# A change to a kernel

A Trainium2 kernel in Tile for eight cores. Each change is traced through the code before it is run; then its result is given, and at the end why.

## The inputs

From the reference program:

~~~python
kernel_name = 'mk_cond_resid_d4_seqx_r8_66fecd'
~~~

The reference program's inputs, by name, type and shape, before any split over the cores:

~~~text
x: bfloat16 [64, 32, 256]
cond_2048: bfloat16 [64, 256]
L0_cond_ada_w: bfloat16 [256, 1536]
L0_cond_ada_b: bfloat16 [1536]
L0_cond_qkv_w: bfloat16 [256, 6144]
L0_cond_qkv_b: bfloat16 [6144]
L0_cond_out_w: bfloat16 [2048, 256]
L0_cond_out_b: bfloat16 [256]
L0_cond_ffn_w1: bfloat16 [256, 1024]
L0_cond_ffn_b1: bfloat16 [1024]
L0_cond_ffn_w2: bfloat16 [1024, 256]
L0_cond_ffn_b2: bfloat16 [256]
L1_cond_W_ih: bfloat16 [256, 768]
L1_cond_W_hh: bfloat16 [256, 768]
L1_cond_b_ih: bfloat16 [768]
L1_cond_b_hh: bfloat16 [768]
L2_cond_rms_weight: bfloat16 [256]
L2_cond_Wk: bfloat16 [256, 256]
L2_cond_Wo: bfloat16 [256, 256]
L2_cond_ln_gamma: bfloat16 [256]
L2_cond_ln_beta: bfloat16 [256]
L3_cond_coupling: bfloat16 [256, 256]
L3_cond_bias: bfloat16 [256]
~~~

## The kernel

This version passes the check below. Parts that the changes do not touch are left out, as marked.

~~~python
import math
import concourse.bass as bass
import concourse.tile as tile
from concourse import mybir
from concourse.masks import make_identity
F32 = mybir.dt.float32
BF16 = mybir.dt.bfloat16
ACT = mybir.ActivationFunctionType
ALU = mybir.AluOpType
AX = mybir.AxisListType
PE, DVE, ACTE, POOL = (mybir.EngineType.PE, mybir.EngineType.DVE, mybir.EngineType.Activation, mybir.EngineType.Pool)
DT = 0.01
A1 = 0.5 * DT
EPS_FHN = 0.08
ALPHA = 0.7
BETA = 0.8
CLAMP = 20.0
SHIFT = ALPHA / BETA
KAPPA = 0.5 * DT * EPS_FHN
A_ADA, A_QKV, A_OWN, A_END = 0, 12, 60, 76
R_OUT, R_F2, R_RMS, R_GAM, R_BET, R_L3B, R_C1, R_END = 0, 2, 4, 6, 8, 10, 12, 14
def input_shard_spec():
    return {"x": (("core_a", "core_b", "hbm"), None, None)}
def kernel(tc, ins, outs):
# ... lines 25 to 27 left out
    with tc.sbuf_pool(name="const", bufs=1) as cp, tc.sbuf_pool(name="work", bufs=2) as wp:
        ident = cp.tile([128, 128], BF16, name="ident")
        make_identity(nc, ident[:])
        rowsA = cp.tile([A_END, 128], BF16, name="rowsA")
        rowsB = cp.tile([R_END, 128], BF16, name="rowsB")
        x_tok = cp.tile([128, 2, 256], BF16, name="x_tok")
# ... lines 34 to 38 left out
        ada_w1 = cp.tile([128, 2, 512], BF16, name="ada_w1")
        nc.sync.dma_start(out=ada_w1[:], in_=asrc[:, :, 0:512])
        qkv_w = [cp.tile([128, 2, 3, 512], BF16, name=f"qkv_w{i}") for i in range(4)]
# ... lines 42 to 45 left out
        ada_w2 = cp.tile([128, 2, 1024], BF16, name="ada_w2")
# ... lines 47 to 51 left out
        b1row = cp.tile([1, 1024], BF16, name="b1row")
        nc.sync.dma_start(out=b1row[:], in_=ins["L0_cond_ffn_b1"][:].unsqueeze(0))
        brz = cp.tile([2, 512], BF16, name="brz")
        bn = cp.tile([1, 2, 256], BF16, name="bn")
# ... lines 56 to 58 left out
        wnat = cp.tile([128, 3, 2, 256], BF16, name="wnat")
        for j, key in enumerate(("L2_cond_Wk", "L2_cond_Wo", "L3_cond_coupling")):
            nc.sync.dma_start(out=wnat[:, j], in_=ins[key][:, :].rearrange("(k p) m -> p k m", p=128))
        out_w = cp.tile([128, 16, 256], BF16, name="out_w")
        nc.sync.dma_start(out=out_w[:], in_=ins["L0_cond_out_w"][:, :].rearrange("(h p) m -> p h m", p=128))
        w1 = cp.tile([128, 2, 1024], BF16, name="w1")
        nc.sync.dma_start(out=w1[:], in_=ins["L0_cond_ffn_w1"][:, :].rearrange("(k p) m -> p k m", p=128))
        w2 = cp.tile([128, 8, 256], BF16, name="w2")
        nc.sync.dma_start(out=w2[:], in_=ins["L0_cond_ffn_w2"][:, :].rearrange("(k p) m -> p k m", p=128))
        wih = cp.tile([128, 2, 768], BF16, name="wih")
        nc.sync.dma_start(out=wih[:], in_=ins["L1_cond_W_ih"][:, :].rearrange("(k p) m -> p k m", p=128))
        whh = cp.tile([128, 2, 768], BF16, name="whh")
        nc.sync.dma_start(out=whh[:], in_=ins["L1_cond_W_hh"][:, :].rearrange("(k p) m -> p k m", p=128))
        ones = cp.tile([128, 128], BF16, name="ones")
        nc.vector.memset(ones[:], 1.0)
        eps6 = cp.tile([128, 1], F32, name="eps6")
        nc.vector.memset(eps6[:], 1e-6)
        junk = cp.tile([128, 4], F32, name="junk")
        VA = cp.tile([128, A_END], F32, name="VA")
        V = cp.tile([128, R_END], F32, name="V")
        ada1 = cp.tile([128, 4, 8], F32, name="ada1")
        ada2 = cp.tile([128, 8, 8], F32, name="ada2")
        x1s = cp.tile([128, 2, 8, 32], F32, name="x1s")
        x1b = cp.tile([128, 2, 256], BF16, name="x1b")
        x2s = cp.tile([128, 2, 8, 32], F32, name="x2s")
        cown = VA[:, A_OWN:A_OWN + 16].rearrange("p (b c) -> p c b", c=2)
        def mm(o, l, r, start, stop):
            nc.tensor.matmul(o, l, r, start=start, stop=stop, skip_group_check=True)
        with tc.psum_pool(name="ps0", bufs=4) as pp, tc.psum_pool(name="ps0b", bufs=1) as pb, tc.sbuf_pool(name="l1", bufs=1) as gp, \
                tc.sbuf_pool(name="lw", bufs=3) as lw, tc.sbuf_pool(name="l0", bufs=1) as lp:
            def bank(dt=F32, n=512):
                return pp.tile([128, n], dt, name="bank", tag="bank")
# ... lines 91 to 93 left out
            xn = lp.tile([128, 2, 256], BF16, name="xn")
            mv = lp.tile([128, 2, 2], F32, name="mv")
            for g in range(2):
                st = wp.tile([128, 6], F32, name="st")
                nc.vector.bn_stats(st[:], x_tok[:, g, :])
                nc.vector.bn_aggr(mv[:, g, :], st[:])
            sd = lp.tile([128, 2], F32, name="sd")
            rstd = lp.tile([128, 2], F32, name="rstd")
# ... lines 102 to 108 left out
            condT = lp.tile([128, 2, 8], BF16, name="condT")
            nc.vector.tensor_copy(condT[:].rearrange("p c b -> p b c"), pv[:, A_OWN:A_OWN + 16].rearrange("p (b c) -> p b c", c=2))
            nc.vector.tensor_copy(VA[:], pv[:, :A_END])
            bvb = lp.tile([128, 16], BF16, name="bvb")
            nc.vector.tensor_copy(bvb[:], pv[:, A_QKV + 32:A_QKV + 48])
            def ada_mm(w, n):
                pa = bank()
                pav = pa[:, :n * 8].rearrange("p (m b) -> p m b", b=8)
                for m in range(n):
                    for k in range(2):
                        mm(pav[:, m, :], w[:, k, m * 128:(m + 1) * 128], condT[:, k, :], k == 0, k == 1)
                return pav
            def bc8(ap, n):
                return ap.unsqueeze(2).broadcast_to([128, n, 8])
            pav = ada_mm(ada_w1, 4)
# ... lines 124 to 129 left out
            x1T = lp.tile([128, 2, 256], BF16, name="x1T")
            b32 = lambda ap: ap.unsqueeze(2).broadcast_to([128, 8, 32])
            t8 = lambda ap: ap.rearrange("p (b t) -> p b t", t=32)
            tmp = [lp.tile([128, 8, 32], F32, name=f"tmp{c}") for c in range(2)]
# ... lines 134 to 139 left out
            attnT = lp.tile([128, 16, 256], BF16, name="attnT")
            xT = lp.tile([128, 2, 256], F32, name="xT")
            sc = 128 ** -0.5
            def project(hg):
                W = qkv_w[hg]
                kT = wp.tile([128, 4, 256], BF16, name="kT")
                qT = wp.tile([128, 4, 256], BF16, name="qT")
                vv = wp.tile([128, 2, 512], BF16, name="vv")
# ... lines 148 to 161 left out
            def project_v(hg, vv):
                for g in range(2):
                    pq = bank()
                    for k in range(2):
                        mm(pq[:], x1T[:, k, g * 128:(g + 1) * 128], qkv_w[hg][:, k, 2, :], k == 0, k == 1)
                    nc.scalar.copy(vv[:, g, :], pq[:])
            def scores(hg, kT, qT):
# ... lines 169 to 175 left out
                mx = wp.tile([128, 8], F32, name="mx")
                nc.vector.tensor_reduce(mx[:], psv, AX.X, ALU.max)
                sh = wp.tile([128, 8, 32], F32, name="sh")
                nc.vector.tensor_tensor(sh[:], psv, mx[:].unsqueeze(2).broadcast_to([128, 8, 32]), ALU.subtract)
                ex = wp.tile([128, 8, 32], F32, name="ex")
                nc.scalar.activation(ex[:], sh[:], ACT.Exp, scale=sc)
                sm = wp.tile([128, 8], F32, name="sm")
                nc.vector.tensor_reduce(sm[:], ex[:], AX.X, ALU.add)
                rs = wp.tile([128, 8], F32, name="rs")
                nc.vector.reciprocal(rs[:], sm[:])
                pr = wp.tile([128, 8, 32], BF16, name="pr")
                nc.vector.tensor_tensor(pr[:], ex[:], rs[:].unsqueeze(2).broadcast_to([128, 8, 32]), ALU.mult)
                pT = wp.tile([128, 256], BF16, name="pT")
                nc.vector.transpose(pT[:], pr[:].rearrange("p n t -> p (n t)"))
                return pT, ex
            def values(hg, vv, pT):
                po = [pb.tile([128, 512], F32, name=f"po{i}", tag=f"po{i}") for i in range(4)]
# ... lines 193 to 204 left out
            def project_out(hg, first, last):
                for g in range(2):
                    for m in range(2):
                        for h in range(4 * hg, 4 * hg + 4):
                            mm(py[:, m * 256 + g * 128:m * 256 + (g + 1) * 128], out_w[:, h, m * 128:(m + 1) * 128], attnT[:, h, g * 128:(g + 1) * 128],
                               first and h == 4 * hg and g == 0 and m == 0, last and h == 15)
            st_ = {}
            for hg in range(4):
# ... lines 213 to 225 left out
                if hg == 3:
# ... lines 227 to 239 left out
                    ob = lp.tile([128, 2], F32, name="ob")
                    nc.vector.tensor_tensor(ob[:], pbv[:, 0:2], V[:, R_OUT:R_OUT + 2], ALU.add)
                    og = lp.tile([128, 2, 8], F32, name="og")
                    nc.vector.tensor_tensor(og[:], ada2[:, 0:2], bc8(ob[:], 2), ALU.mult)
                    og2 = lp.tile([128, 2, 8], F32, name="og2")
                    nc.vector.tensor_tensor(og2[:], ada2[:, 6:8], bc8(V[:, R_F2:R_F2 + 2], 2), ALU.mult)
                    xg = lp.tile([128, 2, 8, 32], F32, name="xg")
                    xg2 = lp.tile([128, 2, 8, 32], F32, name="xg2")
# ... lines 248 to 256 left out
            moff = lp.tile([128, 128], BF16, name="moff")
            nc.gpsimd.memset(moff[:], -1.0 / 256)
            mdiag = lp.tile([128, 128], BF16, name="mdiag")
            nc.gpsimd.tensor_tensor(mdiag[:], ident[:], moff[:], ALU.add)
            def half(ap, g):
                return ap.rearrange("p c (b t) -> p c b t", t=32)[:, :, 4 * g:4 * g + 4]
            def bh(ap, g):
                return ap[:, :, 4 * g:4 * g + 4].unsqueeze(3).broadcast_to([128, 2, 4, 32])
            def flat(t_):
                return t_[:].rearrange("p c b t -> p c (b t)")
            pr_ = pb.tile([128, 32, 2, 8], F32, name="pr_", tag="po0")
            pz_ = pb.tile([128, 32, 2, 8], F32, name="pz_", tag="po1")
            ph_ = [pb.tile([128, 16, 2, 8, 2], F32, name=f"ph{i}", tag=f"po{2 + i}") for i in range(2)]
# ... lines 270 to 280 left out
            wb = pp.tile([128, 512], F32, name="wb", tag="bank")
            def keep_warm(n, src):
                for _ in range(n):
                    mm(wb[:, :256], ones[:], src, True, True)
            keep_warm(6, attnT[:, 15, :])
            hh = [{}, {}]
            for g in range(2):
                d = hh[g]
                t1 = lp.tile([128, 2, 4, 32], F32, name=f"t1_{g}")
                nc.vector.tensor_tensor(t1[:], half(py[:].rearrange("p (c n) -> p c n", c=2), g), bh(ada2[:, 0:2], g), ALU.mult)
                xrb = lp.tile([128, 2, 4, 32], BF16, name=f"xrb{g}")
                nc.vector.tensor_tensor(xrb[:], t1[:], xg[:, :, 4 * g:4 * g + 4], ALU.add)
                xx = lp.tile([128, 2, 4, 32], F32, name=f"xx{g}")
                nc.gpsimd.tensor_tensor(xx[:], t1[:], xg2[:, :, 4 * g:4 * g + 4], ALU.add)
                d.update(t1=t1, xrb=xrb, xx=xx)
            for g in range(2):
# ... lines 297 to 304 left out
                sq = lp.tile([128, 2, 128], BF16, name=f"sq{g}")
                nc.scalar.activation(sq[:], pcv, ACT.Square)
                d.update(pc=pc, sq=sq)
            for g in range(2):
# ... lines 309 to 313 left out
                xs = lp.tile([128, 2, 4, 32], F32, name=f"xs{g}")
                nc.vector.tensor_tensor(xs[:], pc[:, :256].rearrange("p (c b t) -> p c b t", c=2, b=4), bh(ada2[:, 4:6], g), ALU.mult)
                sd2 = lp.tile([128, 1], F32, name=f"sd2{g}")
                nc.scalar.activation(sd2[:], pc[:, 256:257], ACT.Sqrt, bias=eps6[:], scale=1.0 / 256)
                rs2 = lp.tile([128, 1], F32, name=f"rs2{g}")
                nc.vector.reciprocal(rs2[:], sd2[:])
                dg = lp.tile([128, 128], BF16, name=f"dg{g}")
# ... lines 321 to 323 left out
                t2 = lp.tile([128, 2, 4, 32], F32, name=f"t2_{g}")
                nc.vector.tensor_tensor(flat(t2), flat(xs), pc[:, 384:512].unsqueeze(1).broadcast_to([128, 2, 128]), ALU.mult)
                x2T = lp.tile([128, 2, 4, 32], BF16, name=f"x2T{g}")
                nc.vector.tensor_tensor(x2T[:], t2[:], bh(ada2[:, 2:4], g), ALU.add)
                d.update(x2T=x2T)
            for g in range(2):
                d = hh[g]
                gl = lp.tile([128, 8, 128], BF16, name=f"gl{g}")
# ... lines 332 to 341 left out
            for g in range(2):
# ... lines 343 to 347 left out
                t3 = lp.tile([128, 2, 4, 32], F32, name=f"t3_{g}")
# ... lines 349 to 351 left out
            ps_ = [pp.tile([128, 512], F32, name=f"ps{i}", tag="bank") for i in range(2)]
# ... lines 353 to 362 left out
            def scaled(name, src, v, shape):
                t_ = cp.tile(shape, BF16, name=name)
                nc.gpsimd.tensor_scalar(t_[:], src, v, None, ALU.mult)
                return t_
            def quad(name, c1, c3):
                q = cp.tile([128, 16, 4], F32, name=name)
                nc.vector.memset(q[:], 0.0)
                nc.vector.memset(q[:, :, 1], c1)
                nc.vector.memset(q[:, :, 3], c3)
                return q
# ... lines 373 to 379 left out
            WMAX = A1 * (CLAMP ** 3 / 3.0 - CLAMP)
            KB = KAPPA * BETA
            wkT = cp.tile([128, 2, 256], BF16, name="wkT")
            wom = cp.tile([128, 2, 256], BF16, name="wom")
            wC = cp.tile([128, 2, 256], BF16, name="wC")
            wC2 = cp.tile([128, 2, 256], BF16, name="wC2")
            wC3 = cp.tile([128, 2, 256], BF16, name="wC3")
            wC6 = cp.tile([128, 2, 256], BF16, name="wC6")
            mrow = cp.tile([128, 2, 256], BF16, name="mrow")
            for k in range(2):
                nc.gpsimd.tensor_copy(mrow[:, k, k * 128:(k + 1) * 128], mdiag[:])
                nc.gpsimd.tensor_copy(mrow[:, k, (1 - k) * 128:(2 - k) * 128], moff[:])
            qkbc = cp.tile([128, 2, 128], BF16, name="qkbc")
            x2b = cp.tile([128, 2, 8, 32], BF16, name="x2b")
            blk = cp.tile([128, 2, 8, 8], F32, name="blk")
            blkb = cp.tile([128, 2, 8, 8], BF16, name="blkb")
            xb = cp.tile([128, 2, 8, 32], F32, name="xb")
            xe = cp.tile([128, 2, 8, 32], F32, name="xe")
            x3s = cp.tile([128, 2, 8, 32], F32, name="x3s")
            E = cp.tile([128, 2, 8, 32], F32, name="E")
            AE6 = cp.tile([128, 32, 16], F32, name="AE6")
            AE3b = cp.tile([128, 32, 16], BF16, name="AE3b")
            bsh = gp.tile([128, 2], F32, name="bsh")
            c16 = lambda ap: ap.rearrange("p (c b) -> p c b", c=2)
            rz = gp.tile([128, 32], F32, name="rz")
            nz = gp.tile([128, 32], F32, name="nz")
            nc.vector.memset(rz[:], 0.0)
            nc.vector.memset(nz[:], 0.0)
            hb = lw.tile([128, 32], BF16, name="hb")
            hf = lw.tile([128, 32], F32, name="hf")
            nc.vector.tensor_copy(hb[:, 1::2].rearrange("p (c b) -> p c b", c=2), cown)
            nc.vector.tensor_copy(hf[:, 1::2].rearrange("p (c b) -> p c b", c=2), cown)
            def new(name, dt=F32, bufs=None):
                return lw.tile([128, 16], dt, name=name, bufs=bufs) if bufs else lw.tile([128, 16], dt, name=name)
            def d3(ap):
                return ap.unsqueeze(2).broadcast_to([128, ap.shape[1], 3])
            def inj(i, w, src, start=False, which="ts"):
                if "t" in which:
                    mm(tb[i], w[:], src, start, True)
                if "s" in which:
                    mm(sb[i][:, :, 1:4], w[:], d3(src), start, True)
            def couple(i, w, T, which, ms=(0, 1)):
                for m in ms:
                    for k in range(2):
                        l = w[:, k, m * 128:(m + 1) * 128]
                        r = T[:, k * 8:k * 8 + 8]
                        if which == "t":
                            mm(tb[i][:, m * 8:m * 8 + 8], l, r, False, True)
                        else:
                            mm(sb[i][:, m * 8:m * 8 + 8, 1:4], l, d3(r), False, True)
            def tanh(src):
                T = new("T", BF16, 6)
                nc.scalar.activation(T[:], src, ACT.Tanh, scale=third)
                return T
            def scan(src, q):
                w = lw.tile([128, 16, 4], BF16, name="w", bufs=6)
                nc.vector.tensor_tensor_scan(w[:].rearrange("p n w -> p (n w)"), q[:].rearrange("p n w -> p (n w)"), src.rearrange("p n w -> p (n w)"), 0.0, ALU.add, ALU.mult)
                return w
            def clip(name, src, lo, hi, dt=F32):
                o = new(name, dt)
                nc.vector.tensor_scalar(o[:], src, lo, hi, ALU.max, ALU.min)
                return o
            def stt(name, in0, s, in1, dt=F32):
                o = new(name, dt)
                nc.vector.scalar_tensor_tensor(o[:], in0, s, in1, ALU.mult, ALU.add)
                return o
            def ptt(name, a, b, op, dt=F32):
                o = new(name, dt)
                nc.gpsimd.tensor_tensor(o[:], a, b, op)
                return o
            def amul(name, src, v, dt=F32):
                o = new(name, dt)
                nc.scalar.mul(o[:], src, v)
                return o
            man = tc.manual_schedule(engines={PE, DVE, ACTE})
            man.__enter__()
            xc = None
            def centre(th, first):
                for m in range(2):
                    o = xc[m][:, :256].rearrange("p (b t) -> p b t", t=32)[:, :, th * 16:th * 16 + 16]
                    for k in range(2):
                        mm(o, mrow[:, k, m * 128:(m + 1) * 128], x2b[:, k, :, th * 16:th * 16 + 16], first and k == 0, False)
            N = 2
            P_LO, P_HI = 3 * A1 * (-CLAMP - SHIFT), 3 * A1 * (CLAMP - SHIFT)
            tb, sb = [None] * 3, [None] * 3
            def plain(i, pool, tag):
                b_ = pool.tile([128, 512], F32, name=f"TB{i}", tag=tag)
                tb[i] = b_[:, :16]
            def quads(i, pool, tag):
                b_ = pool.tile([128, 512], F32, name=f"SB{i}", tag=tag)
                nc.vector.memset(b_[:, :64], 0.0)
                sb[i] = b_[:, :64].rearrange("p (n w) -> p n w", w=4)
                return b_
            KQ = 2 * KAPPA * A1 / 3.0
            C3 = 1 - KB * (1 - KB)
            def pmuls():
                return [amul(f"pm{i}", P3[:], f) for i, f in enumerate(
                    (2 * C3, 2 * C3 + 2 * third * (2 - KB - (2 + KB) * C3), -(1 - KB), third * (1 - 2 * KB) + 2 * third * C3 * C3))]
            def stage(i, w, T, srcs, order):
                for o in order.split():
                    if o[0] == "c":
                        couple(i, w, T, o[1], (int(o[2]),) if len(o) > 2 else (0, 1))
                    else:
                        m_, src = srcs[o[0]]
                        inj(i, m_, src, which=o[1])
            acc = None
            for t in range(32):
# ... lines 487 to 498 left out
                zz = lw.tile([128, 16, 2], F32, name="zz")
                zt = lw.tile([128, 16], F32, name="zt")
                pzt = pz_[:, t].rearrange("p c b -> p (c b)")
                nc.scalar.activation(zt[:], pzt, ACT.Sigmoid)
                nc.scalar.activation(zz[:, :, 0], pzt, ACT.Sigmoid, scale=-1.0)
                so = ps_[t % 2][:, :32]
                nc.vector.tensor_tensor_scan(so, rz[:], ph_[th][:, tl].rearrange("p c b w -> p (c b w)"), 0.0, ALU.mult, ALU.add)
                nc.vector.tensor_tensor(zz[:, :, 1], zt[:], hf[:, 1::2], ALU.mult)
                nc.scalar.activation(nz[:, 1::2], so[:, 1::2], ACT.Tanh)
                hb = lw.tile([128, 32], BF16, name="hb")
                hf = lw.tile([128, 32], F32, name="hf")
                zzf = zz[:].rearrange("p n w -> p (n w)")
                nc.vector.tensor_tensor_scan(hb[:], nz[:], zzf, 0.0, ALU.mult, ALU.add)
                nc.vector.tensor_tensor_scan(hf[:], nz[:], zzf, 0.0, ALU.mult, ALU.add)
                hv = hf[:, 1::2].rearrange("p (c b) -> p c b", c=2)
                n = t // 4
                nc.gpsimd.tensor_tensor(x2s[:, :, :, t], x1s[:, :, :, t], hv, ALU.add)
                nc.gpsimd.tensor_tensor(x2b[:, :, :, t], x1s[:, :, :, t], hv, ALU.add)
                if t % 4 == 1:
                    acc = lw.tile([128, 2, 8], F32, name="acc")
                    nc.gpsimd.tensor_tensor(acc[:], x2s[:, :, :, t - 1], x2s[:, :, :, t], ALU.add)
                elif t % 4 == 2:
                    acc2 = lw.tile([128, 2, 8], F32, name="acc2")
                    nc.gpsimd.tensor_tensor(acc2[:], acc[:], x2s[:, :, :, t], ALU.add)
                    if t == 30:
                        acc3 = lw.tile([128, 2, 8], F32, name="acc3")
                        nc.gpsimd.tensor_tensor(acc3[:], acc2[:], x1s[:, :, :, 31], ALU.add)
                elif t % 4 == 3 and t < 31:
                    nc.gpsimd.tensor_tensor(blk[:, :, n], acc2[:], x2s[:, :, :, t], ALU.add)
                    nc.gpsimd.tensor_tensor(blkb[:, :, n], acc2[:], x2s[:, :, :, t], ALU.add)
                if t == 1:
                    qr = gp.tile([128, 2], BF16, name="qr")
                    nc.vector.tensor_tensor(qr[:], V[:, R_C1:R_C1 + 2], V[:, R_RMS:R_RMS + 2], ALU.mult)
                    nc.vector.tensor_scalar(bsh[:], V[:, R_L3B:R_L3B + 2], -SHIFT, None, ALU.add)
                    nc.vector.tensor_tensor(bsh[:], bsh[:], V[:, R_BET:R_BET + 2], ALU.add)
                if t == 2:
                    pqk = pp.tile([128, 512], F32, name="pqk", tag="bank")
                    for hc in range(2):
                        for k in range(2):
                            mm(pqk[:, hc:hc + 1], wnat[:, 0, k, hc * 128:(hc + 1) * 128], qr[:, k:k + 1], hc + k == 0, k == 1)
                    nc.vector.tensor_copy(qkbc[:], pqk[:, 0:2].unsqueeze(2).broadcast_to([128, 2, 128]))
                if 3 <= t < 7 or t == 8 or t == 10:
                    i, c = ((0, 0), (0, 1), (1, 0), (1, 1), None, (2, 0), None, (2, 1))[t - 3]
                    if i == 1:
                        pw = pp.tile([128, 512], F32, name="pw", tag="bank")
                        for k in range(2):
                            mm(pw[:, :256], wnat[:, 1, k, c * 128:(c + 1) * 128], mrow[:, k, :], k == 0, k == 1)
                    else:
                        pw = pp.tile([128, 1024], BF16, name="pw", tag="bank")
# ... lines 548 to 560 left out
                if t == 18:
                    xc = [pp.tile([128, 512], F32, name=f"xc{m}", tag="bank") for m in range(2)]
# ... lines 563 to 591 left out
            pk = pb.tile([128, 512], F32, name="pk", tag="po0")
            psc = pb.tile([128, 512], F32, name="psc", tag="po1")
# ... lines 594 to 598 left out
            k2 = gp.tile([128, 2, 64], BF16, name="k2")
            nc.scalar.activation(k2[:].rearrange("p m n -> p (m n)"), pk[:, :128], ACT.Square)
            pms = pb.tile([128, 512], F32, name="pms", tag="po0")
            for m in range(2):
                mm(pms[:, :64], ones[:], k2[:, m, :], m == 0, m == 1)
            rms = gp.tile([128, 64], F32, name="rms")
            nc.scalar.activation(rms[:], pms[:, :64], ACT.Sqrt, bias=eps6[:], scale=1.0 / 256)
            nc.scalar.activation(junk[:, 1:2], rms[:, 0:1], ACT.Exp, scale=0.0)
            centre(1, False)
            rr = gp.tile([128, 64], F32, name="rr")
            nc.vector.reciprocal(rr[:], rms[:])
            scs = gp.tile([128, 8, 8], F32, name="scs")
            nc.vector.tensor_tensor(scs[:].rearrange("p n b -> p (n b)"), psc[:, :64], rr[:], ALU.mult)
            mx = gp.tile([128, 8], F32, name="mx2")
            nc.vector.tensor_reduce(mx[:], scs[:].rearrange("p n b -> p b n"), AX.X, ALU.max)
            sh = gp.tile([128, 8, 8], F32, name="sh2")
            nc.vector.tensor_tensor(sh[:], scs[:], mx[:].unsqueeze(1).broadcast_to([128, 8, 8]), ALU.subtract)
            ex = gp.tile([128, 8, 8], F32, name="ex2")
            nc.scalar.activation(ex[:], sh[:], ACT.Exp)
            for m in range(2):
                nc.gpsimd.tensor_scalar(xe[:, m], x2s[:, m], bsh[:, m:m + 1], None, ALU.add)
            for m in range(2):
                nc.gpsimd.tensor_scalar(xb[:, m], x2s[:, m], V[:, R_BET + m:R_BET + m + 1], None, ALU.add)
            def send(t0, n, engs):
                h = (n + 15) // 16
                k = n // h
                mine = lw.tile([128, h, 256], BF16, name=f"mine{t0}", bufs=1)
                every = lw.tile([128, 8, h, 256], BF16, name=f"every{t0}", bufs=1)
                for i in range(h):
                    for c in range(2):
                        nc.tensor.transpose(pt[:k * 8, (i * 2 + c) * 128:(i * 2 + c + 1) * 128],
                                            OT[t0 + i * k][:, c].rearrange("p b t -> p (b t)"), ident[:])
                nc.vector.tensor_copy(mine[:k * 8].rearrange("p h d -> p (h d)"), pt[:k * 8, :h * 256])
                with tc.collective(replica_groups=[list(range(8))], shared_outs=[every[:k * 8]], sems=1) as cc:
                    (recv,) = cc.sems
                    cc.remote_dma_broadcast_einops(every[:k * 8], mine[:k * 8], remote_sem=recv, repeat="R p h f -> S p R h f")
                    cc.wait_inc(recv, 16, acquire=[every[:k * 8]])
                ov = out[:, :, :].rearrange("(r b) t d -> b t r d", r=8)
                for i in range(h):
                    for b in range(8):
                        engs[b % len(engs)].dma_start(out=ov[b, t0 + i * k:t0 + (i + 1) * k], in_=every[b * k:(b + 1) * k, :, i, :])
            OT = {t0: gp.tile([128, 2, 8, k], BF16, name=f"OT{t0}") for t0, k in ((0, 12), (12, 12), (24, 8))}
            def ot(t):
                t0 = t // 12 * 12
                return OT[t0][:, :, :, t - t0]
            TAIL = 24
            nc.scalar.activation(junk[:, 2:3], ex[:, 0, 0:1], ACT.Sqrt, scale=0.0)
            plain(0, pp, "bank")
            quads(0, pb, "po0")
            plain(2, pp, "bank")
            inj(0, ident, qh[:], start=True)
            couple(0, wC3, T1, "t")
            couple(0, wC3, T1, "s")
            inj(0, nident, p1b[:])
            inj(0, n3ident, w1c[:])
            wbk = gp.tile([128, 2, 8, 8], F32, name="wbk")
            nc.vector.tensor_tensor(wbk[:], blk[:], ex[:].unsqueeze(1).broadcast_to([128, 2, 8, 8]), ALU.mult)
            sm = gp.tile([128, 8], F32, name="sm2")
            nc.vector.tensor_reduce(sm[:], ex[:].rearrange("p n b -> p b n"), AX.X, ALU.add)
            at = gp.tile([128, 2, 8], F32, name="at")
            nc.vector.tensor_reduce(at[:], wbk[:].rearrange("p c n b -> p c b n"), AX.X, ALU.add)
            rs = gp.tile([128, 8], F32, name="rs2")
            nc.vector.reciprocal(rs[:], sm[:])
            atb = gp.tile([128, 2, 8], BF16, name="atb")
            nc.vector.tensor_tensor(atb[:], at[:], rs[:].unsqueeze(1).broadcast_to([128, 2, 8]), ALU.mult)
            for m in range(2):
                o = xc[m][:, :256].rearrange("p (b t) -> p b t", t=32)
                for k in range(2):
                    mm(o, wom[:, k, m * 128:(m + 1) * 128], atb[:, k, :].unsqueeze(2).broadcast_to([128, 8, 32]), False, k == 1)
            sq = gp.tile([128, 2, 256], BF16, name="sq2")
            yg = gp.tile([128, 2, 256], F32, name="yg")
            plain(1, pb, "po1")
            sb1 = quads(1, pb, "po3")
            for m in range(2):
                nc.scalar.activation(sq[:, m], xc[m][:, :256], ACT.Square)
                nc.vector.tensor_scalar(yg[:, m], xc[m][:, :256], V[:, R_GAM + m:R_GAM + m + 1], None, ALU.mult)
            for m in range(2):
                for g in range(2):
                    mm(sb1[:, 128 + g:129 + g], sq[:, m, g * 128:(g + 1) * 128], ones[:, 0:1], m + g == 0, m == 1)
            sd = gp.tile([128, 2], F32, name="sd3")
            nc.scalar.activation(sd[:], sb1[:, 128:130], ACT.Sqrt, bias=eps6[:], scale=1.0 / 256)
            nc.scalar.activation(junk[:, 3:4], sd[:, 0:1], ACT.Tanh, scale=0.0)
            rsd = gp.tile([128, 2], F32, name="rsd")
            nc.vector.reciprocal(rsd[:], sd[:])
            dg = gp.tile([128, 2, 128], BF16, name="dg3")
            pd = pp.tile([128, 512], F32, name="pd", tag="bank")
            for g in range(2):
                nc.vector.tensor_scalar(dg[:, g], ident[:], rsd[:, g:g + 1], None, ALU.mult)
                mm(pd[:, g * 128:(g + 1) * 128], ones[:], dg[:, g], g == 0, True)
            yn = gp.tile([128, 2, 8, 32], F32, name="yn")
            pdv = pd[:, :256].rearrange("p (b t) -> p b t", t=32)
            ygv = yg[:].rearrange("p c (b t) -> p c b t", t=32)
            ev = E[:].rearrange("p c b t -> p t c b")
            def ae(dst, f, t0, t1, eng):
                o = dst[:, t0:t1].rearrange("p t (c b) -> p t c b", c=2)
                if eng is nc.scalar:
                    nc.scalar.mul(o, ev[:, t0:t1], f * A1)
                else:
                    eng.tensor_scalar(o, ev[:, t0:t1], f * A1, None, ALU.mult)
            def drive(t0, t1, eng):
                n = t1 - t0
                nc.vector.tensor_tensor(yn[:, :, :, t0:t1], ygv[:, :, :, t0:t1], pdv[:, :, t0:t1].unsqueeze(1).broadcast_to([128, 2, 8, n]), ALU.mult)
                eng.tensor_tensor(E[:, :, :, t0:t1], yn[:, :, :, t0:t1], xe[:, :, :, t0:t1], ALU.add)
            def outx(t0, t1):
                nc.gpsimd.tensor_tensor(x3s[:, :, :, t0:t1], yn[:, :, :, t0:t1], xb[:, :, :, t0:t1], ALU.add)
            def spread(t):
                if t == 1:
                    ae(AE3b, 3.0, 4, 16, nc.scalar)
                    outx(0, 16)
                if t == 2:
                    ae(AE6, 6.0, 4, 16, nc.scalar)
                if t == 4:
                    ae(AE3b, 3.0, 16, 32, nc.scalar)
                if t == 5:
                    ae(AE6, 6.0, 16, 32, nc.scalar)
                    outx(16, 32)
            drive(0, 4, nc.vector)
            ae(AE3b, 3.0, 0, 4, nc.vector)
            ae(AE6, 6.0, 0, 4, nc.vector)
            inj(0, ident, AE3b[:, 0])
            pt = pp.tile([128, 1024], BF16, name="pt", tag="bank")
            inj(1, ident, AE3b[:, 0], start=True)
            for t in range(32):
                last = t == 31
                if t > 0:
# ... lines 724 to 728 left out
                    Qc = clip("Qc", sb[N][:, :, 1], -3 * CLAMP, 3 * CLAMP)
                    stage(0, wC3, T1, {"q": (ident, qh[:]), "w": (n3ident, w1c[:])}, "ct qt cs wt qs ws")
                T1h = amul("T1h", T1[:], 0.5)
                A6 = ptt("A6", AE6[:, t], pm[0][:], ALU.subtract)
                B6 = ptt("B6", AE6[:, t], pm[1][:], ALU.subtract)
                u6h = ptt("u6h", Qc[:], AE6[:, t], ALU.add, BF16)
                V3 = stt("V3", Qc[:], 1 - 1.5 * KQ, pm[2][:], BF16)
                spread(t)
                inj(N, nident, w1c[:], start=True)
                inj(1, ident, V3[:])
                T2 = tanh(tb[0])
                T12 = ptt("T12", T1h[:], T2[:], ALU.add)
# ... lines 741 to 744 left out
                Z = stt("Z", Qc[:], KQ * (0.5 - KB * C3), pm[3][:])
                V4 = stt("V4", sb[0][:, :, 1], -3 * KQ, G4[:], BF16)
                v2 = stt("v2", w2[:, :, 1], C3 * 54 * KAPPA, Z[:])
                stage(1, wC3, T2, {"w": (n3ident, w2[:, :, 3])}, "ct cs0 wt cs1 ws")
                inj(N, ident, u6h[:])
                inj(N, nident2, w2[:, :, 3])
                inj(0, ident, V4[:], start=True)
                if t == 0:
                    drive(4, 16, nc.gpsimd)
                if t == 2:
                    drive(16, 32, nc.gpsimd)
                T3 = tanh(tb[1])
                T123 = ptt("T123", T12[:], T3[:], ALU.add, BF16)
                if t > 0:
                    qf = amul("qf", Qc[:], third)
                    nc.gpsimd.tensor_tensor(ot(t - 1), c16(qf[:]), x3s[:, :, :, t - 1], ALU.add)
                w3 = scan(sb[1], qd2)
                cs = stt("cs", w2[:, :, 1], -54 * KAPPA * (1 - KB), m2[:])
                v3 = stt("v3", sb[1][:, :, 1], KQ * (1 - KB), v2[:])
                S = stt("S", sb[1][:, :, 1], -KQ, cs[:], BF16)
# ... lines 765 to 767 left out
                inj(N, nident, w3[:, :, 3])
                inj(N, ident, S[:])
                if t == TAIL:
                    send(0, TAIL, [nc.sync])
                T4 = tanh(tb[0])
                w4 = scan(sb[0], qd1)
                if not last:
                    pn = stt("pn", sb[0][:, :, 1], 0.5 * KQ, v3[:])
                    P3 = clip("P3", pn[:], P_LO, P_HI)
                    p1b = clip("p1b", pn[:], P_LO, P_HI, BF16)
                stage(N, wC, T4, {"w": (nident, w4[:, :, 3])}, "cs ct0 ws ct1 wt")
                if not last:
                    inj(0, ident, AE3b[:, t + 1], start=True)
                    inj(1, ident, AE3b[:, t + 1], start=True)
                    inj(0, nident, p1b[:])
            Qc = clip("Qc", sb[N][:, :, 1], -3 * CLAMP, 3 * CLAMP)
            nc.vector.scalar_tensor_tensor(ot(31), c16(Qc[:]), third, x3s[:, :, :, 31], ALU.mult, ALU.add)
            send(TAIL, 32 - TAIL, [nc.sync, nc.scalar])
            man.__exit__(None, None, None)
~~~

## The check

Each version is built for the chip and then run in the instruction-level simulator with its race detector on. The run must end, and the outputs must be finite and agree with the reference within bounds. A version can fail by a data race, a semaphore race, a deadlock, NaN or inf, wrong values, a read of memory that it has not written, or a refusal by the build. The simulator fills memory that was never written with NaN and refuses most reads of bytes that still belong to an earlier tile. Tile gives a tile its slot at its first write; tiles of one tag take their slots in the order in which the code first writes them, while other ready work may be reordered; a deadlock over slots is found when the kernel is built.

## Change 1, to the kernel above

~~~diff
--- before.py
+++ after.py
@@ -71,6 +71,8 @@
         nc.sync.dma_start(out=whh[:], in_=ins["L1_cond_W_hh"][:, :].rearrange("(k p) m -> p k m", p=128))
         ones = cp.tile([128, 128], BF16, name="ones")
         nc.vector.memset(ones[:], 1.0)
+        mean = cp.tile([128, 128], BF16, name="mean")
+        nc.vector.memset(mean[:], 1.0 / 256)
         eps6 = cp.tile([128, 1], F32, name="eps6")
         nc.vector.memset(eps6[:], 1e-6)
         junk = cp.tile([128, 4], F32, name="junk")
@@ -393,13 +395,14 @@
             x2b = cp.tile([128, 2, 8, 32], BF16, name="x2b")
             blk = cp.tile([128, 2, 8, 8], F32, name="blk")
             blkb = cp.tile([128, 2, 8, 8], BF16, name="blkb")
-            xb = cp.tile([128, 2, 8, 32], F32, name="xb")
-            xe = cp.tile([128, 2, 8, 32], F32, name="xe")
             x3s = cp.tile([128, 2, 8, 32], F32, name="x3s")
             E = cp.tile([128, 2, 8, 32], F32, name="E")
             AE6 = cp.tile([128, 32, 16], F32, name="AE6")
             AE3b = cp.tile([128, 32, 16], BF16, name="AE3b")
             bsh = gp.tile([128, 2], F32, name="bsh")
+            csh = gp.tile([128, 2], F32, name="csh")
+            gam3 = gp.tile([128, 2], F32, name="gam3")
+            nc.vector.tensor_scalar(gam3[:], V[:, R_GAM:R_GAM + 2], 3 * A1, None, ALU.mult)
             c16 = lambda ap: ap.rearrange("p (c b) -> p c b", c=2)
             rz = gp.tile([128, 32], F32, name="rz")
             nz = gp.tile([128, 32], F32, name="nz")
@@ -451,9 +454,10 @@
                 o = new(name, dt)
                 nc.scalar.mul(o[:], src, v)
                 return o
-            man = tc.manual_schedule(engines={PE, DVE, ACTE})
+            man = tc.manual_schedule(engines={PE, DVE, ACTE, POOL})
             man.__enter__()
             xc = None
+            NA = 6
             def centre(th, first):
                 for m in range(2):
                     o = xc[m][:, :256].rearrange("p (b t) -> p b t", t=32)[:, :, th * 16:th * 16 + 16]
@@ -462,8 +466,11 @@
             N = 2
             P_LO, P_HI = 3 * A1 * (-CLAMP - SHIFT), 3 * A1 * (CLAMP - SHIFT)
             tb, sb = [None] * 3, [None] * 3
+            tb1 = []
             def plain(i, pool, tag):
                 b_ = pool.tile([128, 512], F32, name=f"TB{i}", tag=tag)
+                if i == 1:
+                    tb1.append(b_)
                 tb[i] = b_[:, :16]
             def quads(i, pool, tag):
                 b_ = pool.tile([128, 512], F32, name=f"SB{i}", tag=tag)
@@ -508,7 +515,8 @@
                 hb = lw.tile([128, 32], BF16, name="hb")
                 hf = lw.tile([128, 32], F32, name="hf")
                 zzf = zz[:].rearrange("p n w -> p (n w)")
-                nc.vector.tensor_tensor_scan(hb[:], nz[:], zzf, 0.0, ALU.mult, ALU.add)
+                if t < 31:
+                    nc.vector.tensor_tensor_scan(hb[:], nz[:], zzf, 0.0, ALU.mult, ALU.add)
                 nc.vector.tensor_tensor_scan(hf[:], nz[:], zzf, 0.0, ALU.mult, ALU.add)
                 hv = hf[:, 1::2].rearrange("p (c b) -> p c b", c=2)
                 n = t // 4
@@ -531,6 +539,7 @@
                     nc.vector.tensor_tensor(qr[:], V[:, R_C1:R_C1 + 2], V[:, R_RMS:R_RMS + 2], ALU.mult)
                     nc.vector.tensor_scalar(bsh[:], V[:, R_L3B:R_L3B + 2], -SHIFT, None, ALU.add)
                     nc.vector.tensor_tensor(bsh[:], bsh[:], V[:, R_BET:R_BET + 2], ALU.add)
+                    nc.vector.tensor_scalar(csh[:], V[:, R_L3B:R_L3B + 2], -1.0, SHIFT, ALU.mult, ALU.add)
                 if t == 2:
                     pqk = pp.tile([128, 512], F32, name="pqk", tag="bank")
                     for hc in range(2):
@@ -600,9 +609,9 @@
             nc.scalar.activation(k2[:].rearrange("p m n -> p (m n)"), pk[:, :128], ACT.Square)
             pms = pb.tile([128, 512], F32, name="pms", tag="po0")
             for m in range(2):
-                mm(pms[:, :64], ones[:], k2[:, m, :], m == 0, m == 1)
+                mm(pms[:, :64], mean[:], k2[:, m, :], m == 0, m == 1)
             rms = gp.tile([128, 64], F32, name="rms")
-            nc.scalar.activation(rms[:], pms[:, :64], ACT.Sqrt, bias=eps6[:], scale=1.0 / 256)
+            nc.scalar.activation(rms[:], pms[:, :64], ACT.Sqrt, bias=eps6[:], scale=1.0)
             nc.scalar.activation(junk[:, 1:2], rms[:, 0:1], ACT.Exp, scale=0.0)
             centre(1, False)
             rr = gp.tile([128, 64], F32, name="rr")
@@ -615,34 +624,40 @@
             nc.vector.tensor_tensor(sh[:], scs[:], mx[:].unsqueeze(1).broadcast_to([128, 8, 8]), ALU.subtract)
             ex = gp.tile([128, 8, 8], F32, name="ex2")
             nc.scalar.activation(ex[:], sh[:], ACT.Exp)
+            x3e = gp.tile([128, 2, 8, 32], F32, name="x3e")
             for m in range(2):
-                nc.gpsimd.tensor_scalar(xe[:, m], x2s[:, m], bsh[:, m:m + 1], None, ALU.add)
-            for m in range(2):
-                nc.gpsimd.tensor_scalar(xb[:, m], x2s[:, m], V[:, R_BET + m:R_BET + m + 1], None, ALU.add)
-            def send(t0, n, engs):
-                h = (n + 15) // 16
-                k = n // h
-                mine = lw.tile([128, h, 256], BF16, name=f"mine{t0}", bufs=1)
-                every = lw.tile([128, 8, h, 256], BF16, name=f"every{t0}", bufs=1)
-                for i in range(h):
-                    for c in range(2):
-                        nc.tensor.transpose(pt[:k * 8, (i * 2 + c) * 128:(i * 2 + c + 1) * 128],
-                                            OT[t0 + i * k][:, c].rearrange("p b t -> p (b t)"), ident[:])
-                nc.vector.tensor_copy(mine[:k * 8].rearrange("p h d -> p (h d)"), pt[:k * 8, :h * 256])
-                with tc.collective(replica_groups=[list(range(8))], shared_outs=[every[:k * 8]], sems=1) as cc:
+                nc.gpsimd.tensor_scalar(x3e[:, m], x2s[:, m], bsh[:, m:m + 1], 3 * A1, ALU.add, ALU.mult)
+            x60 = gp.tile([128, 2, 8], F32, name="x60")
+            nc.gpsimd.tensor_scalar(x60[:], x3e[:, :, :, 0], 2.0, None, ALU.mult)
+            PIECES = {0: 11, 11: 11, 22: 10}
+            OT = {t0: gp.tile([128, 2, 8, k], BF16, name=f"OT{t0}") for t0, k in PIECES.items()}
+            mine = {t0: gp.tile([8 * k, 256], BF16, name=f"mine{t0}") for t0, k in PIECES.items()}
+            pts = {}
+            def move(t0, c, pe, eng=None):
+                if (t0, c) not in pts:
+                    b_ = pp.tile([128, 1024], BF16, name=f"pt{t0}{c}", tag="bank")
+                    pts[t0, c] = b_[:8 * PIECES[t0], :128]
+                o = pts[t0, c]
+                if pe:
+                    nc.tensor.transpose(o, OT[t0][:, c].rearrange("p b t -> p (b t)"), ident[:])
+                elif eng is nc.scalar:
+                    eng.copy(mine[t0][:, c * 128:(c + 1) * 128], o)
+                else:
+                    nc.vector.tensor_copy(mine[t0][:, c * 128:(c + 1) * 128], o)
+            def send(t0):
+                k = PIECES[t0]
+                every = gp.tile([64, k, 256], BF16, name=f"every{t0}")
+                src = mine[t0][:].rearrange_multi_partition("(b t) f -> b t f", b=8)
+                with tc.collective(replica_groups=[list(range(8))], shared_outs=[every[:]], sems=1) as cc:
                     (recv,) = cc.sems
-                    cc.remote_dma_broadcast_einops(every[:k * 8], mine[:k * 8], remote_sem=recv, repeat="R p h f -> S p R h f")
-                    cc.wait_inc(recv, 16, acquire=[every[:k * 8]])
-                ov = out[:, :, :].rearrange("(r b) t d -> b t r d", r=8)
-                for i in range(h):
-                    for b in range(8):
-                        engs[b % len(engs)].dma_start(out=ov[b, t0 + i * k:t0 + (i + 1) * k], in_=every[b * k:(b + 1) * k, :, i, :])
-            OT = {t0: gp.tile([128, 2, 8, k], BF16, name=f"OT{t0}") for t0, k in ((0, 12), (12, 12), (24, 8))}
+                    cc.remote_dma_broadcast_einops(every[:], src, remote_sem=recv, repeat="R b t f -> S (R b) t f")
+                    cc.wait_inc(recv, 16, acquire=[every[:]])
+                nc.sync.dma_start(out=out[:, t0:t0 + k, :], in_=every[:])
             def ot(t):
-                t0 = t // 12 * 12
+                t0 = t // 11 * 11
                 return OT[t0][:, :, :, t - t0]
-            TAIL = 24
             nc.scalar.activation(junk[:, 2:3], ex[:, 0, 0:1], ACT.Sqrt, scale=0.0)
+            moves = {12: (0, 0), 13: (0, 1), 23: (11, 0), 24: (11, 1)}
             plain(0, pp, "bank")
             quads(0, pb, "po0")
             plain(2, pp, "bank")
@@ -661,62 +676,71 @@
             nc.vector.reciprocal(rs[:], sm[:])
             atb = gp.tile([128, 2, 8], BF16, name="atb")
             nc.vector.tensor_tensor(atb[:], at[:], rs[:].unsqueeze(1).broadcast_to([128, 2, 8]), ALU.mult)
+            plain(1, pb, "po1")
+            sb1 = quads(1, pb, "po3")
+            vb = sb1[:, 128:130]
+            pd = tb1[0][:, 128:384]
+            sq = gp.tile([128, 2, 32, 8], BF16, name="sq2")
+            yg = gp.tile([128, 2, 8, 32], F32, name="yg")
             for m in range(2):
                 o = xc[m][:, :256].rearrange("p (b t) -> p b t", t=32)
                 for k in range(2):
                     mm(o, wom[:, k, m * 128:(m + 1) * 128], atb[:, k, :].unsqueeze(2).broadcast_to([128, 8, 32]), False, k == 1)
-            sq = gp.tile([128, 2, 256], BF16, name="sq2")
-            yg = gp.tile([128, 2, 256], F32, name="yg")
-            plain(1, pb, "po1")
-            sb1 = quads(1, pb, "po3")
-            for m in range(2):
-                nc.scalar.activation(sq[:, m], xc[m][:, :256], ACT.Square)
-                nc.vector.tensor_scalar(yg[:, m], xc[m][:, :256], V[:, R_GAM + m:R_GAM + m + 1], None, ALU.mult)
+                nc.scalar.activation(sq[:, m].rearrange("p t b -> p b t"), o, ACT.Square)
+                nc.vector.tensor_scalar(yg[:, m], o, gam3[:, m:m + 1], None, ALU.mult)
             for m in range(2):
                 for g in range(2):
-                    mm(sb1[:, 128 + g:129 + g], sq[:, m, g * 128:(g + 1) * 128], ones[:, 0:1], m + g == 0, m == 1)
+                    mm(vb[:, g:g + 1], sq[:, m, g * 16:g * 16 + 16].rearrange("p t b -> p (t b)"), ones[:, 0:1], m + g == 0, m == 1)
             sd = gp.tile([128, 2], F32, name="sd3")
-            nc.scalar.activation(sd[:], sb1[:, 128:130], ACT.Sqrt, bias=eps6[:], scale=1.0 / 256)
+            nc.scalar.activation(sd[:], vb, ACT.Sqrt, bias=eps6[:], scale=1.0 / 256)
             nc.scalar.activation(junk[:, 3:4], sd[:, 0:1], ACT.Tanh, scale=0.0)
             rsd = gp.tile([128, 2], F32, name="rsd")
             nc.vector.reciprocal(rsd[:], sd[:])
-            dg = gp.tile([128, 2, 128], BF16, name="dg3")
-            pd = pp.tile([128, 512], F32, name="pd", tag="bank")
-            for g in range(2):
-                nc.vector.tensor_scalar(dg[:, g], ident[:], rsd[:, g:g + 1], None, ALU.mult)
-                mm(pd[:, g * 128:(g + 1) * 128], ones[:], dg[:, g], g == 0, True)
+            dg = [gp.tile([128, 128], BF16, name=f"dg3{g}") for g in range(2)]
+            nc.vector.tensor_scalar(dg[0][:], ident[:], rsd[:, 0:1], None, ALU.mult)
+            nc.gpsimd.tensor_scalar(dg[1][:], ident[:], rsd[:, 1:2], None, ALU.mult)
+            mm(pd[:, 0:128], ones[:], dg[0][:], True, True)
+            pdt = pd.rearrange("p (t b) -> p b t", b=8)
+            pds = gp.tile([128, 256], F32, name="pds")
+            pdst = pds[:].rearrange("p (t b) -> p b t", b=8)
+            pt_ = lambda ap: ap.rearrange("p c b t -> p t c b")
+            tcb = lambda ap: ap.rearrange("p t (c b) -> p t c b", c=2)
+            two = lambda ap, n: ap.unsqueeze(1).broadcast_to([128, 2, 8, n])
             yn = gp.tile([128, 2, 8, 32], F32, name="yn")
-            pdv = pd[:, :256].rearrange("p (b t) -> p b t", t=32)
-            ygv = yg[:].rearrange("p c (b t) -> p c b t", t=32)
-            ev = E[:].rearrange("p c b t -> p t c b")
-            def ae(dst, f, t0, t1, eng):
-                o = dst[:, t0:t1].rearrange("p t (c b) -> p t c b", c=2)
-                if eng is nc.scalar:
-                    nc.scalar.mul(o, ev[:, t0:t1], f * A1)
-                else:
-                    eng.tensor_scalar(o, ev[:, t0:t1], f * A1, None, ALU.mult)
-            def drive(t0, t1, eng):
-                n = t1 - t0
-                nc.vector.tensor_tensor(yn[:, :, :, t0:t1], ygv[:, :, :, t0:t1], pdv[:, :, t0:t1].unsqueeze(1).broadcast_to([128, 2, 8, n]), ALU.mult)
-                eng.tensor_tensor(E[:, :, :, t0:t1], yn[:, :, :, t0:t1], xe[:, :, :, t0:t1], ALU.add)
-            def outx(t0, t1):
-                nc.gpsimd.tensor_tensor(x3s[:, :, :, t0:t1], yn[:, :, :, t0:t1], xb[:, :, :, t0:t1], ALU.add)
-            def spread(t):
-                if t == 1:
-                    ae(AE3b, 3.0, 4, 16, nc.scalar)
-                    outx(0, 16)
-                if t == 2:
-                    ae(AE6, 6.0, 4, 16, nc.scalar)
-                if t == 4:
-                    ae(AE3b, 3.0, 16, 32, nc.scalar)
-                if t == 5:
-                    ae(AE6, 6.0, 16, 32, nc.scalar)
-                    outx(16, 32)
-            drive(0, 4, nc.vector)
-            ae(AE3b, 3.0, 0, 4, nc.vector)
-            ae(AE6, 6.0, 0, 4, nc.vector)
+            yn0 = gp.tile([128, 2, 8], F32, name="yn0")
+            nc.vector.tensor_tensor(yn0[:], yg[:, :, :, 0], pd[:, 0:8].unsqueeze(1).broadcast_to([128, 2, 8]), ALU.mult)
+            nc.vector.tensor_tensor(c16(AE3b[:, 0]), yn0[:], x3e[:, :, :, 0], ALU.add)
+            nc.vector.scalar_tensor_tensor(c16(AE6[:, 0]), yn0[:], 2.0, x60[:], ALU.mult, ALU.add)
             inj(0, ident, AE3b[:, 0])
-            pt = pp.tile([128, 1024], BF16, name="pt", tag="bank")
+            CUT = [0, NA, 13, 20, 26, 32]
+            PLAN = {0: (None, (0, "act2"), ((0, "act"), (0, "act4"), (0, "act4"), (1, "act2"))),
+                    1: ((1, "pool"), (2, "pool"), ((3, "act"), (3, "act4"), (4, "act"), (4, "act4"))),
+                    2: ((3, "pool"), (4, "pool"), ((5, "act"), (5, "act4"), (6, "act"), (6, "act4"))),
+                    3: ((5, "pool"), (6, "pool"), ((7, "act"), (7, "act4"), (8, "act"), (8, "act4"))),
+                    4: ((7, "pool"), (8, "pool"), ((9, "act"), (9, "act4"), (10, "act"), (10, "act4")))}
+            def spread(t, at):
+                if (t, at) == (0, "dve"):
+                    nc.vector.tensor_tensor(yn[:, :, :, 0:NA], yg[:, :, :, 0:NA], two(pdt[:, :, 0:NA], NA), ALU.mult)
+                if (t, at) == (0, "pe"):
+                    mm(pd[:, 128:256], ones[:], dg[1][:], True, True)
+                if (t, at) == (1, "act"):
+                    nc.scalar.copy(pds[:, NA * 8:], pd[:, NA * 8:])
+                for i, (a, b_, four) in PLAN.items():
+                    w = slice(CUT[i], CUT[i + 1])
+                    n = CUT[i + 1] - CUT[i]
+                    if a == (t, at):
+                        nc.gpsimd.tensor_tensor(yn[:, :, :, w], yg[:, :, :, w], two(pdst[:, :, w], n), ALU.mult)
+                    if b_ == (t, at):
+                        nc.gpsimd.tensor_tensor(E[:, :, :, w], yn[:, :, :, w], x3e[:, :, :, w], ALU.add)
+                    for j, f in enumerate(four):
+                        if f != (t, at):
+                            continue
+                        if j == 0:
+                            nc.scalar.copy(tcb(AE3b[:, w]), pt_(E[:, :, :, w]))
+                        elif j == 1:
+                            nc.scalar.mul(tcb(AE6[:, w]), pt_(E[:, :, :, w]), 2.0)
+                        else:
+                            nc.scalar.activation(x3s[:, j - 2, :, w], E[:, j - 2, :, w], ACT.Identity, bias=csh[:, j - 2:j - 1], scale=1.0 / (3 * A1))
             inj(1, ident, AE3b[:, 0], start=True)
             for t in range(32):
                 last = t == 31
@@ -731,12 +755,17 @@
                 T1h = amul("T1h", T1[:], 0.5)
                 A6 = ptt("A6", AE6[:, t], pm[0][:], ALU.subtract)
                 B6 = ptt("B6", AE6[:, t], pm[1][:], ALU.subtract)
+                spread(t, "dve")
                 u6h = ptt("u6h", Qc[:], AE6[:, t], ALU.add, BF16)
+                if t - 1 in moves:
+                    move(*moves[t - 1], False)
                 V3 = stt("V3", Qc[:], 1 - 1.5 * KQ, pm[2][:], BF16)
-                spread(t)
                 inj(N, nident, w1c[:], start=True)
+                if t in moves:
+                    move(*moves[t], True)
                 inj(1, ident, V3[:])
                 T2 = tanh(tb[0])
+                spread(t, "act2")
                 T12 = ptt("T12", T1h[:], T2[:], ALU.add)
                 w2 = scan(sb[0], qd1)
                 G4 = stt("G4", Qc[:], 1 + 3 * KB * KQ, A6[:])
@@ -749,11 +778,9 @@
                 inj(N, ident, u6h[:])
                 inj(N, nident2, w2[:, :, 3])
                 inj(0, ident, V4[:], start=True)
-                if t == 0:
-                    drive(4, 16, nc.gpsimd)
-                if t == 2:
-                    drive(16, 32, nc.gpsimd)
+                spread(t, "pe")
                 T3 = tanh(tb[1])
+                spread(t, "act")
                 T123 = ptt("T123", T12[:], T3[:], ALU.add, BF16)
                 if t > 0:
                     qf = amul("qf", Qc[:], third)
@@ -767,9 +794,11 @@
                 couple(N, wC2, T123, "s")
                 inj(N, nident, w3[:, :, 3])
                 inj(N, ident, S[:])
-                if t == TAIL:
-                    send(0, TAIL, [nc.sync])
+                if t in (15, 26):
+                    send(0 if t == 15 else 11)
+                spread(t, "pool")
                 T4 = tanh(tb[0])
+                spread(t, "act4")
                 w4 = scan(sb[0], qd1)
                 if not last:
                     pn = stt("pn", sb[0][:, :, 1], 0.5 * KQ, v3[:])
@@ -782,5 +811,9 @@
                     inj(0, nident, p1b[:])
             Qc = clip("Qc", sb[N][:, :, 1], -3 * CLAMP, 3 * CLAMP)
             nc.vector.scalar_tensor_tensor(ot(31), c16(Qc[:]), third, x3s[:, :, :, 31], ALU.mult, ALU.add)
-            send(TAIL, 32 - TAIL, [nc.sync, nc.scalar])
+            for c in range(2):
+                move(22, c, True)
+            for c in range(2):
+                move(22, c, False, (nc.vector, nc.scalar)[c])
+            send(22)
             man.__exit__(None, None, None)
~~~

### Trace

1. Hunks in order.
- `mean`: new [128,128] BF16, filled with 1/256.
- `xb` and `xe` go; `csh` and `gam3` are added.
- `manual_schedule` gains POOL; `NA = 6`; `plain(1)` also records its bank in `tb1`.
- The `hb` scan is skipped at t=31; `csh` is written at t=1.
- `pms` uses `mean`, and its Sqrt uses scale 1.0.
- `x3e` and `x60` are written on Pool; `PIECES`, `OT`, `mine`, `move` and `send` are rewritten.
- `plain(1)`/`quads(1)` move up; `vb` is in the po3 bank and `pd` in TB1's po1 bank at columns 128:384. `sq` becomes t-major.
- `dg` is split in two; `pds`, `yn0`, `CUT`, `PLAN` and a new `spread(t, at)` arrive.
- The loop calls `move`, `spread` and `send` at t=15 and 26; the tail makes the last piece.

2. Algebra. 1/256 is exact in BF16, so `mean` matmuls with scale 1.0 equal `ones` with 1/256. `gam3` is 3·A1·gamma and `x3e` is 3·A1·(x2+bsh), so `E` holds 3·A1 times the old E. `AE3b` is its copy and `AE6` its double. `x3s` is E/(3·A1)+csh = yn + x2 + (L3B−SHIFT+BET) + (−L3B+SHIFT) = yn + x2 + BET, the old value. For t=0, 2·yn0 + `x60` is the same as 2·(yn0+x3e). Values agree.

3. Layout. `sq[:, m]` is written through "p t b -> p b t" while `o` is (b t): matched. `vb[:, g]` takes stationary columns (t b) for t in 16g..16g+15, so `rsd[:, g]` sits at partition (t−16g)·8+b. `ones` times `dg[g]` puts it in `pd` column t·8+b. `pdt` reads "p (t b) -> p b t", and `pd[:, 0:8]` is t=0. Consistent.

4. Does `pd` damage TB1's accumulation, as both share one bank? The Trainium skill's PSUM page says a starting matmul clears the bits of the whole 2 KiB bank but not the data. Order on PE: `mm(pd[:, 0:128], ..., True, True)`; `inj(1, ident, AE3b[:, 0], start=True)`; at t=0 `inj(1, ident, V3[:])`; `stage(1, wC3, T2, ...)`; then `spread(0, "pe")` runs `mm(pd[:, 128:256], ..., True, True)`. All printed additions to `tb[1]` are issued before that clear. After it, `tanh(tb[1])` only reads, and the next write is `inj(1, ident, AE3b[:, t + 1], start=True)`. The first half of `pd` loses bits, yet is never added to, so its bytes stay readable. The lines 741-744 and 765-767 are left out; nothing printed puts a `tb[1]` addition there.

5. Bank conflicts in that bank: DVE reads columns 0:48 of `pd` at (0,"dve"), and ACT copies 48:256 at (1,"act"), while PE and ACT use TB1. All are views of one tile, and Tile serializes same-bank pairs of engines within a tensor. The ACT copy follows the second matmul in code order and depends on it.

6. `vb` in `sb1`: the m+g==0 matmul clears, g=1 finds clear bits and overwrites, and m=1 adds to both. `quads` memset columns 0:64 remain as data. Sqrt reads `vb` before `inj(1, ..., start=True)` clears. Sound.

7. `spread` by hand. Piece 0 (t 0:6): yn at (0,dve), E on Pool at (0,act2), `AE3b` at (0,act), ahead of `inj(0, ident, AE3b[:, 1])` at the end of t=0. `AE6` comes at (0,act4), before A6 at t=1. `x3s` halves come at (0,act4) and (1,act2), before the `ot(0)` write at t=1. Column 0 of `AE3b` is rewritten after its printed reads with the same quantity.
Piece 1 (6:13): `pds` at (1,act), yn at (1,pool), E at (2,pool), `AE3b` at (3,act), `AE6` at (3,act4), `x3s` by (4,act4). First use is at the end of t=5.
Piece 2 (13:20) is done by t=6, piece 3 (20:26) by t=8, piece 4 (26:32) by t=10. `pds` columns from 48 cover t≥6 exactly. No column is read unwritten.

8. Pool legality: GpSimd takes `pdst` in SBUF rather than `pd` in PSUM, and `dg[1]`, `x3e`, `x60`, `yn` and `E` are all SBUF. `Identity` with `csh[:, c:c+1]` is a per-partition bias on ACT. Each Pool op is lane-wise, so consecutive Pool instructions meet only their own partitions.

9. PSUM slots. Tag "bank" has 4. At the xc stage xc0, xc1 and TB0 are live, and TB2 is first written in the loop at t=0. `pt00` (t=12) and `pt01` (t=13) can take the slots of xc0 and xc1, last read before the loop. `pt110` (t=23) must not wait on TB0. The slot comes from a free pool: the earlier loop needs that too, as `ps_[0..1]` stay live while `pqk` and six `pw` tiles pass through. `pt00` is last read at t=13, so t=23, t=24 and the tail find free slots. TB1 takes po1 after `psc`, whose reader `scs` precedes; po3 follows `ph_[1]`.

10. Could POOL in the manual schedule close a cycle? Each Pool instruction consumes results written earlier in code, and each `lw` tag in the printed lines holds few live tiles. A collective wait on Pool at t=15 needs the other cores to reach t=15, which depends on nothing later. Left-out lines may hold Pool work; nothing shown makes them wait backwards.

11. Pieces. `ot(t)`: 0..10, 11..21, 22..31, with indices up to 10, 10 and 9. `ot(10)` is written at t=11, and its transposes are at t=12 and 13 with copies at 13 and 14, then `send` at 15. `ot(21)` is written at t=22; transposes 23 and 24, copies 24 and 25, send 26. The tail transposes after `ot(31)`. Transpose output [88,128] BF16 has an even width, unit step, and its own bank.

12. `send`. `mine` partition is b·k+t; source view (b,t,f); destination partition R·8+b, then t. `out[:, t0:t0 + k, :]` has rows (r b), as the old `ov` split had. The suspicion is `rearrange_multi_partition`: the DMA page warns that an SBUF-side pattern whose later dimension steps partitions mis-addresses under the DGE. Here the view is made by a dedicated function and handed to the remote broadcast helper, whose lowering is not printed. The Trainium skill does not say how that helper splits it. This stays open as a risk of wrong values or a refusal.

13. `hb` at t=31: a tile neither written nor read in printed lines; x2s and x2b use `hf`. Lines 563-591 are left out.

14. Space: gone are xb, xe (4 KiB) and mine/every (13.5 KiB). New are every 16 KiB, mine 1.5 KiB, x3e 2 KiB, pds 1 KiB and mean 0.25 KiB. Growth is near 3.5 KiB; the full total cannot be formed, and the printed large tiles are far under the limit.

15. Weighing: no certain fault was found. The riskiest new access is the second `pd` matmul clearing TB1's bank, closed by its place after `stage(1, ...)` and before the next `start=True`. The multi-partition source is the remaining doubt. The forecast is that the version should pass.

Verdict before the run: it passes the check (chance of passing: 77 in 100).

### Result

The version passed the check.

## Why change 1 passed

A near version read memory that it had not written, or went out of bounds:

~~~text
concourse.bass_interp.WorkerFailure: Worker process crashed during simulation: 1 (exit code 1), 2 (exit code 1), 3 (exit code 1), 4 (exit code 1), 5 (exit code 1), 6 (exit code 1), 7 (exit code 1), 8 (exit code 1)
Worker 1 raised RuntimeError: Attempt to read data for sbuf tensor E_1164 (id: 138) accessed memory that's uninitialized
(The other workers' errors are in this exception's `raised`, and on stderr.)
~~~

From that version to this one:

~~~diff
--- before.py
+++ after.py
@@ -714,5 +714,5 @@
             inj(0, ident, AE3b[:, 0])
             CUT = [0, NA, 13, 20, 26, 32]
-            PLAN = {0: (None, (0, "pool"), ((0, "act"), (0, "act4"), (0, "act4"), (1, "act2"))),
+            PLAN = {0: (None, (0, "act2"), ((0, "act"), (0, "act4"), (0, "act4"), (1, "act2"))),
                     1: ((1, "pool"), (2, "pool"), ((3, "act"), (3, "act4"), (4, "act"), (4, "act4"))),
                     2: ((3, "pool"), (4, "pool"), ((5, "act"), (5, "act4"), (6, "act"), (6, "act4"))),
~~~

The most fragile place is piece 0 of `PLAN`. Within one trip of the loop the printed calls run `spread(t, "dve")`, `"act2"`, `"pe"`, `"act"`, `"pool"`, `"act4"`. `E[:, :, :, 0:6]` is written by the Pool add whose slot is the second entry of `PLAN[0]`. It is first read at (0, "act") by `nc.scalar.copy(tcb(AE3b[:, w]), pt_(E[:, :, :, w]))`.

The near version put that write at (0, "pool"), which comes after (0, "act"). Tile builds dependencies from the order in which the code issues accesses, so the copy had no earlier writer to wait for, and the later add could only be ordered behind it. The message says a read of `E_1164` met uninitialized memory. It does not name the instruction; in the printed code that copy is the only read of `E` issued before the moved add.

`(0, "act2")` places the add after `T2` and before `T3`, ahead of the copy. Its own inputs are ready in code order: `yn` for columns 0:6 is written at (0, "dve"), and `x3e` before the loop. The other pieces write E one trip before their copy: (2, "pool") against (3, "act"), (4, "pool") against (5, "act"), and so on.

The deciding rule, that a read is fed only by a write issued before it, comes from how Tile tracks accesses; the message confirms the symptom.

The trace in hindsight. The forecast was right. Step 7 decided it: it put E "at (0,act2), `AE3b` at (0,act)" and followed every piece until it is done, though it did not say how thin that margin is. Step 15 named the second `pd` matmul as the riskiest access instead; its closing argument holds on the printed lines. Step 10 speaks of a collective wait on Pool at t=15: `cc.wait_inc(recv, 16, acquire=[every[:]])` is not one, as it only declares the count that `recv` will gain and itself holds no engine, and this core's later accesses to `every`, here the output DMA, wait for it. Its conclusion that no cycle closes stands. Step 12's doubt about `rearrange_multi_partition` is settled for the build and the simulator only; on a chip it is not run. Step 10 rested partly on unseen Pool lines, steps 4 and 13 on left-out lines, and step 14 on a total that could not be formed; the pass settles these for the checker.

To carry over. When work is spread over named slots of an unrolled loop by a table, write out the order in which one trip calls those slots and check, for the first piece above all, that each buffer's write slot comes before its first read slot.
